# A change to a kernel

A Trainium2 kernel in raw Bass. Each change is traced through the code before it is run; then its result is given, and at the end why.

## The inputs

From the reference program:

~~~python
kernel_name = 'mk_decoder_preln_d2_seqx_r8_05be36'
~~~

The reference program's inputs, by name, type and shape:

~~~text
x: float32 [16, 64, 256]
ctx_1024: float32 [16, 64, 128]
mask_BxS2_bf1: bool [16, 64]
L0_attn_W_in: float32 [1280, 256]
L0_attn_W_dt: float32 [512, 128]
L0_attn_b_dt: float32 [512]
L0_attn_conv_w: float32 [512, 1, 4]
L0_attn_conv_b: float32 [512]
L0_attn_A_log: float32 [512, 16]
L0_attn_D_param: float32 [512]
L0_attn_W_out: float32 [256, 512]
L0_xattn_Wq: float32 [256, 2048]
L0_xattn_Wk: float32 [128, 2048]
L0_xattn_Wv: float32 [128, 2048]
L0_xattn_Wo: float32 [2048, 256]
L0_xattn_gq: float32 [128]
L0_xattn_gk: float32 [128]
L0_ffn_w_router: float32 [2, 256]
L0_ffn_w_fc: float32 [2, 1024, 256]
L0_ffn_w_proj: float32 [2, 256, 1024]
L1_attn_Wqkv: float32 [768, 256]
L1_attn_b_qkv: float32 [768]
L1_attn_Wout: float32 [256, 256]
L1_attn_b_out: float32 [256]
L1_xattn_Wq: float32 [256, 2048]
L1_xattn_Wk: float32 [128, 1024]
L1_xattn_Wv: float32 [128, 1024]
L1_xattn_Wo: float32 [2048, 256]
L1_ffn_w_gate: float32 [1024, 256]
L1_ffn_w_up: float32 [1024, 256]
L1_ffn_w_down: float32 [256, 1024]
~~~

## The kernel

This version passes the check below. Parts that the changes do not touch are left out, as marked.

~~~python
from contextlib import ExitStack
import concourse.bass as bass
from concourse import mybir
F32 = mybir.dt.float32
BF16 = mybir.dt.bfloat16
U8 = mybir.dt.uint8
ALU = mybir.AluOpType
ACT = mybir.ActivationFunctionType
AX = mybir.AxisListType
B, S, D = 16, 64, 256
TOK = B * S
NT = TOK // 128
KH = D // 128
HALF = TOK // 2
EPS = 1e-5
DI, DXB, DST, DCONV, DTR = 512, 64, 16, 4, 128
NK = DI // 128
CD, HD, NH = 128, 128, 16
NKV = 8
HID = 1024
HB = HID // 128
HDS = D // NH
M_X, M_B, M_C, M_DT = DI, 2 * DI, 2 * DI + DXB, 3 * DI + DXB
M_COLS = M_DT + DTR
MAGIC = 1.5 * 2.0 ** 23
NEG = -1e30
QSCALE = float(HD) ** -0.5
LOG1P_SPLIT = 2.0 ** -8
class Counted:
    def __init__(self, sem):
        self.sem, self.n = sem, 0
    def on(self, ins):
        ins.then_inc(self.sem, 1)
        self.n += 1
        return ins
def work_turns(order):
    seen, turns = {"act": 0, "dve": 0}, {}
    for w, (job, by) in enumerate(order):
        seen[by] += 1
        turns[job] = (w, by, seen[by])
    return turns
def program(nc, io, out):
    ctx = ExitStack()
    with ctx:
        def sb(name, shape, dt=F32):
            return ctx.enter_context(nc.sbuf_tensor(name, shape, dt))
        sems = {}
        def sem(name):
            if name not in sems:
                sems[name] = ctx.enter_context(nc.semaphore(name))
            return sems[name]
# ... lines 52 to 65 left out
        head_mask = sb("head_mask", [128, 8])
        a_log = sb("a_log", [128, NK, DST])
        mpar = sb("mpar", [128, NK, 8])
        qkb = sb("qkb", [128, 4])
        ps = ctx.enter_context(nc.psum_tensor("ps", [128, 8, 512], F32))
# ... lines 71 to 92 left out
        m_wdt = view("B", 14, [DI])
        m_wout = view("B", 16, [NK, D])
        m_sb = view("B", 20, [2, TOK], BF16, 96)
        m_sc = [view("B", 24 + 8 * i, [4, TOK], BF16, 96) for i in range(2)]
# ... lines 97 to 105 left out
        m_hc = [view("C", 24 + 4 * i, [TOK]) for i in range(2)]
        m_u = view("C", 32, [NK, TOK])
        m_delta = [view("C", 48 + 4 * i, [B, S]) for i in range(2)]
        m_du = view("C", 56, [TOK])
# ... lines 110 to 166 left out
        def tiles2(a):
            return ps[:, a, :].rearrange("p (t n) -> p t n", t=2)
        def pair(a):
            return ps[:, a:a + 2, :].rearrange("p a n -> p (a n)")
        def spread(col8):
            return col8.unsqueeze(2).to_broadcast([128, NT, S])
        def proj_no(what, k):
            if what == "low rank":
                return 1
            if k == 0 and what != "z":
                return {"B": 2, "dt": 3, "C": 4, "u": 5}[what]
            if what == "z":
                return 9 + 4 * k if k < NK - 1 else 6 + 4 * k
            return 5 + 4 * (k - 1) + {"dt": 1, "u": 2, "C": 3}[what]
        def hc_done(eng, u):
            eng.wait_ge(sem("m_hc_even" if u % 2 == 0 else "m_hc_odd"), u // 2 + 1)
        PROJ_PAIR = {"u": 4, "C": 6, "dt": 0, "B": 2}
        def proj_pair(what, k):
            return PROJ_PAIR[what] if k == 0 and what != "z" else 6
        def head_order(layer):
            order = [(("wvo", i, 0), "dve") for i in range(NH // 2)]
# ... lines 188 to 201 left out
        TURNS = [work_turns(head_order(0)), work_turns(head_order(1))]
        block = ctx.enter_context(nc.Block())
        @block.sync
        def _(sp):
            def load(dst, src, name):
                sp.dma_start(dst, src).then_inc(sem(name), 16)
# ... lines 208 to 223 left out
            def stack_c(k):
                for part in range(3):
                    for a in range(4):
                        load(m_sc[k % 2][32 * part:32 * part + 32, a, :], m_part[part][32 * a:32 * a + 32, :],
                             "ld_sc")
# ... lines 229 to 237 left out
            load(ctxn[:, :, :], io["ctxn"], "ld_x0")
            for k in range(1, NK):
                sp.wait_ge(sem("m_parts"), k + 1)
                if k >= 2:
                    hc_done(sp, DST * (k - 1) - 2)
                    hc_done(sp, DST * (k - 1) - 1)
                stack_c(k)
            sp.wait_ge(sem("m_delta"), NK)
            sp.wait_ge(sem("m_u"), NK)
            load(wq, io["x0_wq"], "ld_x0")
            load(wk, io["x0_wk"], "ld_x0")
# ... lines 249 to 269 left out
        def _(pool):
            step = Counted(sem("pool_step"))
            def after(ins):
                step.on(ins)
                pool.wait_ge(step.sem, step.n)
# ... lines 275 to 287 left out
            def last_part(k):
                pool.wait_ge(sem("m_r1"), k + 1)
                pool.wait_ge(sem("m_p1"), k + 1)
                pool.tensor_tensor(m_part[2], m_rest, m_part[1], ALU.subtract).then_inc(sem("m_parts"), 1)
# ... lines 292 to 295 left out
            last_part(0)
            for u in range(1, NK * DST, 2):
                k, n = u // DST, u % DST
                pool.wait_ge(sem("m_scan"), u + 1)
                pool.wait_ge(sem("m_cs"), u // 2 + 1)
                if u >= 2:
                    pool.wait_ge(sem("m_y"), u - 1)
                pool.tensor_tensor(m_hc[1], m_cs, m_h[1], ALU.mult).then_inc(sem("m_hc_odd"), 1)
                if k < NK - 1:
                    if n in (3, 5, 7):
                        cubic(k + 1, (n - 3) // 2)
# ... lines 307 to 320 left out
        def _(act):
            step = Counted(sem("act_step"))
            def after(ins):
                step.on(ins)
                act.wait_ge(step.sem, step.n)
            def norm_rows(ln, transposed=True):
                for g in range(4):
                    act.wait_ge(sem("ln_var"), 4 * ln + g + 1)
                    r = rstd[:, 2 * g:2 * g + 2]
                    after(act.activation(r, mv[:, 2 * g:2 * g + 2, 1], ACT.Ln, bias=eps_col))
                    act.activation(r, r, ACT.Exp, scale=-0.5).then_inc(sem("ln_rstd"), 1)
                if transposed:
                    for g in range(4):
                        act.wait_ge(sem("ln_tr"), 4 * ln + g + 1)
                        act.activation(xnT[:, :, 256 * g:256 * g + 256], tiles2(g), ACT.Copy)\
                            .then_inc(sem("ln_T"), 1)
            def exp_tables():
                act.preload_act_table_set("natural_log_exp_and_others")
# ... lines 339 to 343 left out
            def done(what, k):
                act.wait_ge(sem("m_proj"), proj_no(what, k))
                return pair(proj_pair(what, k))
            def part0(k):
                src = done("C", k)
                if k >= 1:
                    act.wait_ge(sem("ld_sc"), 192 * k)
                act.activation(m_part[0], src, ACT.Copy).then_inc(sem("m_p0"), 1)
            def part1(k):
                act.wait_ge(sem("m_r1"), k + 1)
                act.activation(m_part[1], m_rest, ACT.Copy).then_inc(sem("m_p1"), 1)
            def step_in(k):
                src = done("dt", k)
                if k == 0:
                    act.wait_ge(sem("m_b2"), 1)
                else:
                    act.wait_ge(sem("m_delta"), k)
                act.activation(m_dtx, src, ACT.Identity, bias=mpar[:, k, 7:8])
                act.activation(m_e, src, ACT.Abs, bias=mpar[:, k, 7:8]).then_inc(sem("m_ax"), 1)
            def step_log(k):
                act.wait_ge(sem("m_ax"), k + 1)
                after(act.activation(m_e, m_e, ACT.Exp, scale=-1.0))
                act.activation(m_ln, m_e, ACT.Ln, bias=one_col).then_inc(sem("m_ln"), 1)
            def tap0(k):
                act.activation(m_acc, done("u", k), ACT.Copy, scale=mpar[:, k, DCONV - 1:DCONV])\
                    .then_inc(sem("m_tap0"), 1)
            def channels(k):
                act.wait_ge(sem("m_conv"), k + 1)
                act.activation(m_u[:, k, :], m_acc, ACT.Silu, bias=mpar[:, k, 4:5]).then_inc(sem("m_u"), 1)
# ... lines 373 to 383 left out
            exp_tables()
            for u in range(NK * DST):
                k, n = u // DST, u % DST
                if n == 0:
                    act.wait_ge(sem("m_delta"), k + 1)
# ... lines 389 to 392 left out
                if n % 2:
# ... lines 394 to 396 left out
                    act.activation(m_cs, pair(2), ACT.Copy).then_inc(sem("m_cs"), 1)
                if k < NK - 1:
                    if n == 2:
                        step_in(k + 1)
# ... lines 401 to 406 left out
                    if n == 12:
                        part1(k + 1)
                    if n == DST - 1:
                        channels(k + 1)
                if n == DST - 1:
                    z = done("z", k)
                    act.wait_ge(sem("m_yg"), k)
                    if k < NK - 1:
                        act.wait_ge(sem("m_delta"), k + 2)
                    act.activation(m_zs, z, ACT.Silu).then_inc(sem("m_zs"), 1)
                    exp_tables()
            def cross(layer):
                turns, tag = TURNS[layer], f"x{layer}"
                filled, freed = sem(tag + "_filled"), sem(tag + "_free_act")
                def bank(job):
                    w = turns[job][0]
                    act.wait_ge(filled, w + 1)
                    return ps[:, 6 + w % 2, :]
# ... lines 425 to 429 left out
                def exps(i):
                    act.wait_ge(sem(tag + "_shift"), i + 1)
                    act.activation(sm_e, sm_t, ACT.Exp).then_inc(sem(tag + "_exp"), 1)
                def queries(h):
                    for c in range(2):
                        b = bank(("q", h, c))
                        if layer == 0:
                            act.activation(q_sq[:, c * HALF:c * HALF + HALF], b, ACT.Square)
                            a = h % 2 * TOK + c * HALF
                            act.activation(q_T[:, a:a + HALF], b, ACT.Copy).then_inc(freed, 1)
                        else:
                            dst = q_T.rearrange("p (b a q) -> p b a q", a=2, q=S)[:, 8 * c:8 * c + 8, h % 2, :]
                            act.activation(dst, b.rearrange("p (b q) -> p b q", q=S), ACT.Copy).then_inc(freed, 1)
                def keys(h):
                    if h >= 1:
                        act.wait_ge(sem("x0_kT"), 2 * h)
                    for c in range(2):
                        cs = slice(c * HALF, c * HALF + HALF)
                        b = bank(("k", h, c))
                        act.activation(k_sq[:, cs], b, ACT.Square)
                        act.activation(k_gain[:, cs], b, ACT.Copy, scale=g_col).then_inc(freed, 1)
# ... lines 451 to 465 left out
                for i in range(NH // 2 + 1):
                    for a in range(2):
                        h = 2 * i + a
                        if h < NH:
                            queries(h)
                        if i >= 1 and a == 0:
                            exps(i - 1)
                        if h < NH and layer == 0:
                            keys(h)
                            norms(h)
# ... lines 476 to 486 left out
            act.wait_ge(sem("f_ld"), 1)
            act.activation(small[:, 24:32], small[:, 16:24], ACT.Exp, scale=-1.0).then_inc(sem("f_e"), 1)
            for n in range(4 * HB):
                act.wait_ge(sem("f_leaky"), n + 1)
                if n >= 4:
                    act.wait_ge(sem("f_pr"), n - 3)
                act.activation(f_act[n % 4], f_leaky[n % 2], ACT.Square).then_inc(sem("f_act"), 1)
            norm_rows(3)
            for n in range(8):
                act.wait_ge(sem("a_proj"), n + 1)
                dst = (a_q if n < 4 else a_k)[:, n // 2 % 2, HALF * (n % 2):HALF * (n % 2) + HALF]
                act.activation(dst, ps[:, 4 + n % 4, :], ACT.Identity, bias=qkb[:, n // 2:n // 2 + 1])\
                    .then_inc(sem("a_qk"), 1)
            for i in range(NH + 2):
                if i < NH:
                    act.wait_ge(sem("a_shift"), i + 1)
                    act.activation(a_e[i % 2], a_t[i % 2], ACT.Exp).then_inc(sem("a_exp"), 1)
                if i >= 2:
                    act.wait_ge(sem("a_tr"), i - 1)
                    act.activation(a_pT, ps[:, 5, :].rearrange("p (a b) -> p a b", a=4), ACT.Copy)\
                        .then_inc(sem("a_pT"), 1)
            for g in range(4):
                act.wait_ge(sem("a_otr"), g + 1)
                act.activation(a_oT[:, :, 256 * g:256 * g + 256], tiles2(4 + g), ACT.Copy)\
                    .then_inc(sem("a_oT"), 1)
            norm_rows(4)
            cross(1)
            norm_rows(5, transposed=False)
            act.preload_act_table(ACT.Silu)
            def inputs(g):
                act.wait_ge(sem("t_xtr"), g + 1)
                act.activation(t_xqT[:, :, HALF * g:HALF * g + HALF],
                               ps[:, 7, :].bitcast(BF16).rearrange("p (k n) -> p k n", k=KH), ACT.Copy)\
                    .then_inc(sem("t_xT"), 1)
            inputs(0)
            for t in range(NT + 2):
                if t >= 2:
                    act.wait_ge(sem("t_htr"), t - 1)
                    act.activation(t_hqT, ps[:, 4, :].bitcast(BF16).rearrange("p (k n) -> p k n", k=HB),
                                   ACT.Copy).then_inc(sem("t_hT"), 1)
                if t < NT:
                    act.wait_ge(sem("t_gu"), 2 * t + 1)
                    act.wait_ge(sem("t_sc"), t // 4 + 1)
                    if t >= 2:
                        act.wait_ge(sem("t_prod"), t - 1)
                    act.activation(t_gate[t % 2], pair(0), ACT.Silu, scale=small[:, 56 + t:57 + t])\
                        .then_inc(sem("t_gate"), 1)
                if t == 0:
                    inputs(1)
                if 1 <= t <= NT:
                    act.wait_ge(sem("t_hr"), t)
                    if t >= 3:
                        act.wait_ge(sem("t_htr"), t - 2)
                    act.activation(t_hq[(t - 1) % 2], t_r[(t - 1) % 2], ACT.Identity, bias=magic_col)\
                        .then_inc(sem("t_hq"), 1)
        @block.tensor
        def _(pe):
            def norm_rows(ln):
                for g in range(4):
                    pe.wait_ge(sem("ln_xn"), 8 * ln + 2 * g + 2)
                    for k in range(KH):
                        for a in range(2):
                            last = pe.transpose(tiles2(g)[:, k, 128 * a:128 * a + 128],
                                                xn[:, 2 * g + a, 128 * k:128 * k + 128], ident[:, :])
                    last.then_inc(sem("ln_tr"), 1)
                pe.wait_ge(sem("ln_T"), 4 * ln + 4)
            pe.wait_ge(sem("ld_ident"), 16)
            norm_rows(0)
            pe.wait_ge(sem("ld_m"), 32)
            def project(pair_at, lhs, rows=128, rhs=None, halves=KH, cs=(0, 1)):
                for c in cs:
                    for k in range(halves):
                        last = pe.matmul(ps[0:rows, pair_at + c, :], lhs(k),
                                         (rhs if rhs is not None else xnT[:, k, :])[:, c * HALF:c * HALF + HALF],
                                         start=(k == 0), stop=(k == halves - 1))
                if cs[-1] == 1:
                    last.then_inc(sem("m_proj"), 1)
            def steps(k):
                project(proj_pair("dt", k), lambda _: m_wdt[:, 128 * k:128 * k + 128], 128, m_dtl, 1)
            def columns(what, k, cs=(0, 1)):
                a = {"u": M_X, "C": M_C, "z": 0}[what] + 128 * k
                project(proj_pair(what, k), lambda kh: m_win[:, kh, a:a + 128], cs=cs)
            project(0, lambda k: m_win[:, k, M_DT:M_COLS])
            pe.wait_ge(sem("ld_mx"), 16)
            project(2, lambda k: m_win[:, k, M_B:M_C], 64)
            pe.wait_ge(sem("m_dtl"), 1)
            steps(0)
            columns("C", 0)
            columns("u", 0)
            def put_b(u):
                if u == 0:
                    pe.wait_ge(sem("m_ax"), 1)
                    pe.wait_ge(sem("ld_sb"), 96)
                    pe.wait_ge(sem("ld_const"), 112)
                else:
                    pe.wait_ge(sem("m_dbu"), u)
                for c in range(2):
                    last = pe.matmul(ps[:, c, :], sel_b[:, u % 32, :], m_sb[:, u // 32, c * HALF:c * HALF + HALF],
                                     start=True, stop=True)
                last.then_inc(sem("m_b"), 1)
            def put_c(u):
                k, n = u // DST, u % DST
                if u == 0:
                    pe.wait_ge(sem("mb_r1"), 1)
                else:
                    if u % 2:
                        hc_done(pe, u - 1)
                    else:
                        pe.wait_ge(sem("m_cs"), u // 2)
                if n == 0:
                    pe.wait_ge(sem("ld_sc"), 192 * (k + 1))
                for c in range(2):
                    last = pe.matmul(ps[:, 2 + c, :], sel_c[:, n % 4, :],
                                     m_sc[k % 2][:, n // 4, c * HALF:c * HALF + HALF], start=True, stop=True)
                last.then_inc(sem("m_c"), 1)
            def add_state(u, c):
                k, n = u // DST, u % DST
                hc_done(pe, u)
                if u == 0:
                    pe.wait_ge(sem("m_conv"), 1)
                elif n == 0:
                    pe.wait_ge(sem("m_yd"), k)
                last = pe.matmul(ps[:, 4 + c, :], ident[:, :], m_hc[n % 2][:, c * HALF:c * HALF + HALF],
                                 start=(n == 0), stop=(n == DST - 1))
                if c == 1:
                    last.then_inc(sem("m_y"), 1)
            put_b(0)
            for u in range(NK * DST):
                k, n = u // DST, u % DST
                put_c(u)
                if u >= 1:
                    add_state(u - 1, 0)
                if u + 1 < NK * DST:
                    put_b(u + 1)
                if u >= 1:
                    add_state(u - 1, 1)
                if k < NK - 1:
                    if n == 1:
                        if k == 0:
                            pe.wait_ge(sem("m_r1"), 1)
                        else:
                            pe.wait_ge(sem("m_zs"), k)
                        steps(k + 1)
                    if n in (3, 4):
                        pe.wait_ge(sem("m_ax"), k + 2)
                        columns("u", k + 1, (n - 3,))
                    if n in (7, 9):
                        pe.wait_ge(sem("m_conv"), k + 2)
                        columns("C", k + 1, ((n - 7) // 2,))
                if n in (12, 14):
                    pe.wait_ge(sem("ld_mz"), 16)
                    if k < NK - 1:
                        pe.wait_ge(sem("m_r1"), k + 2)
                    else:
                        pe.wait_ge(sem("m_zs"), k)
                    columns("z", k, ((n - 12) // 2,))
            add_state(NK * DST - 1, 0)
            add_state(NK * DST - 1, 1)
            pe.wait_ge(sem("m_yg"), NK)
            pe.wait_ge(sem("ld_mo"), 16)
            for t in range(NT):
                for k in range(NK):
                    last = pe.matmul(tiles2(t // 2)[:, t % 2, :], m_u[:, k, 128 * t:128 * t + 128], m_wout[:, k, :],
                                     start=(k == 0), stop=(k == NK - 1))
                last.then_inc(sem("m_out"), 1)
            def cross(layer):
                turns, tag = TURNS[layer], f"x{layer}"
                by_turn = {w: (by, n) for w, by, n in turns.values()}
                pe.wait_ge(sem("ld_" + tag), 96 if layer == 0 else 64)
                def bank(job):
                    w = turns[job][0]
                    if w >= 2:
                        by, n = by_turn[w - 2]
                        pe.wait_ge(sem(f"{tag}_free_{by}"), n)
                    return ps[:, 6 + w % 2, :]
                filled = sem(tag + "_filled")
                wv_h, wo_h = (wvT, wo) if layer == 0 else (wvT1, wo1)
                for i in range(NH // 2):
                    b = bank(("wvo", i, 0))
                    for a in range(2):
                        h = 2 * i + a
                        last = pe.matmul(b[:, 256 * a:256 * a + 256], wv_h[:, h if layer == 0 else h // 2, :],
                                         wo_h[:, h, :], start=True, stop=True)
                    last.then_inc(filled, 1)
                if layer == 1:
                    for i in range(NH // 2):
                        b = bank(("wqk", i, 0))
                        for a in range(2):
                            for k in range(KH):
                                c = (2 * a + k) * 128
                                last = pe.matmul(b[:, c:c + 128], wqT1[:, 2 * i + a, 128 * k:128 * k + 128],
                                                 wkT1[:, i, :], start=True, stop=True)
                        last.then_inc(filled, 1)
                def queries(h):
                    for c in range(2):
                        b = bank(("q", h, c))
                        for k in range(KH):
                            w = wq[:, k, HD * h:HD * h + HD] if layer == 0 else wqk[:, h, k, :]
                            last = pe.matmul(b, w, xnT[:, k, c * HALF:c * HALF + HALF],
                                             start=(k == 0), stop=(k == KH - 1))
                        last.then_inc(filled, 1)
                def keys(h):
                    for c in range(2):
                        b = bank(("k", h, c))
                        pe.matmul(b, wk[:, HD * h:HD * h + HD], ctxT[:, c * HALF:c * HALF + HALF],
                                  start=True, stop=True).then_inc(filled, 1)
                def norms(h):
                    for c in range(2):
                        b = bank(("ss", h, c))
                        pe.wait_ge(sem("x0_free_act"), turns[("k", h, c)][2])
                        pe.matmul(b, ones[:, :], k_sq[:, c * HALF:c * HALF + HALF],
                                  start=True, stop=True).then_inc(filled, 1)
                    b = bank(("qn", h, 0))
                    for t in range(NT):
                        last = pe.matmul(b[:, t:t + 1], q_sq[:, 128 * t:128 * t + 128], ones[:, 0:1],
                                         start=True, stop=True)
                    last.then_inc(filled, 1)
                def scores(i):
                    pe.wait_ge(sem(tag + "_free_act"), turns[("q", 2 * i + 1, 1)][2])
                    if i >= 1:
                        pe.wait_ge(sem(tag + "_t"), i)
                    if layer == 0:
                        for a in range(2):
                            pe.wait_ge(sem("x0_kT"), 2 * (2 * i + a) + 2)
                            for b in range(B):
                                q = a * TOK + S * b
                                last = pe.matmul(ps[64 * (b % 2):64 * (b % 2) + 64, 4 + a,
                                                    S * (b // 2):S * (b // 2) + S],
                                                 q_T[:, q:q + S], k_T[a][:, S * b:S * b + S], start=True, stop=True)
                    else:
                        for b in range(B):
                            j, r, s = b // 4, b // 2 % 2, b % 2
                            c = S * (4 * j + 2 * s + r)
                            last = pe.matmul(pair(4)[:, c:c + S], q_T[:, 128 * b:128 * b + 128],
                                             ctxT[:, S * b:S * b + S], start=True, stop=True)
                    last.then_inc(sem(tag + "_s"), 1)
                def turn_probs(i):
                    pe.wait_ge(sem(tag + "_p"), i + 1)
                    for a in range(2):
                        b = bank(("pT", i, a))
                        for m in range(4):
                            c = 8 * a + 2 * m
                            last = pe.transpose(b[:, 128 * m:128 * m + 128],
                                                sm_t[:, c:c + 2, :].rearrange("p a b -> p (a b)"), ident[:, :])
                        last.then_inc(filled, 1)
                def context(i):
                    pe.wait_ge(sem(tag + "_free_dve"), turns[("pT", i, 1)][2])
                    for n in range(4):
                        b = bank(("o", i, n)).rearrange("p (a m q) -> p a m q", a=2, m=4)
                        r, jh = n % 2, n // 2
                        for m in range(4):
                            js = 4 * jh + m
                            if layer == 0:
                                mov = p_T[64 * r:64 * r + 64, :, S * js:S * js + S]
                            else:
                                mov = p_T.rearrange("p c (m a q) -> p (c m) a q", a=2, q=S)[64 * r:64 * r + 64, js]
                            last = pe.matmul(b[:, :, m, :], ctxn[64 * r:64 * r + 64, js, :], mov,
                                             start=True, stop=True)
                        last.then_inc(filled, 1)
                def project_out(i, half):
                    for t in range(4 * half, 4 * half + 4):
                        if t % 2 == 0:
                            pe.wait_ge(sem(tag + "_free_act"), turns[("o", i, 3)][2])
                        for a in range(2):
                            last = pe.matmul(tiles2(t // 2)[:, t % 2, :], o_T[:, a, 128 * t:128 * t + 128],
                                             wvo[:, 2 * i + a, :], start=(i == 0 and a == 0 and t % 2 == 0),
                                             stop=(i == NH // 2 - 1 and a == 1), skip_group_check=True)
                        if t % 2 and i == NH // 2 - 1:
                            last.then_inc(sem(tag + "_out"), 1)
                for i in range(NH // 2 + 2):
                    for a in range(2):
                        h = 2 * i + a
                        if h < NH:
                            queries(h)
                            if layer == 0:
                                keys(h)
                        if i >= 2:
                            project_out(i - 2, a)
                        if h < NH and layer == 0:
                            norms(h)
                    if 1 <= i <= NH // 2:
                        turn_probs(i - 1)
                    if i < NH // 2:
                        scores(i)
                    if 1 <= i <= NH // 2:
                        context(i - 1)
            norm_rows(1)
            cross(0)
# ... lines 775 to 781 left out
            def hidden(n):
                c, e, hb = n // (2 * HB), n // HB % 2, n % HB
                if n == 3:
                    pe.wait_ge(sem("f_diff"), 1)
                if n >= 4:
                    pe.wait_ge(sem("f_leaky"), n - 3)
                for k in range(KH):
                    last = pe.matmul(ps[:, 4 + n % 4, :], f_fc[:, k, HID * e + 128 * hb:HID * e + 128 * hb + 128],
                                     xnT[:, k, c * HALF:c * HALF + HALF], start=(k == 0), stop=(k == KH - 1))
                last.then_inc(sem("f_h"), 1)
            def expert_out(n):
                e, hb = n // HB % 2, n % HB
                pe.wait_ge(sem("f_act"), n + 1)
                if n >= 2 * HB and hb == 0:
                    pe.wait_ge(sem("f_x"), n // HB - 1)
                for t in range(4):
                    last = pe.matmul(tiles2(2 * e + t // 2)[:, t % 2, :], f_act[n % 4][:, 128 * t:128 * t + 128],
                                     f_proj[:, HB * e + hb, :], start=(hb == 0 and t % 2 == 0),
                                     stop=(hb == HB - 1), skip_group_check=True)
                last.then_inc(sem("f_pr"), 1)
# ... lines 802 to 877 left out
            def inputs(g):
                pe.wait_ge(sem("t_xq"), g + 1)
                if g == 1:
                    pe.wait_ge(sem("t_xT"), 1)
                xt = ps[:, 7, :].bitcast(BF16).rearrange("p (k n) -> p k n", k=KH)
                for k in range(KH):
                    for t in range(4):
                        last = pe.transpose(xt[:, k, 128 * t:128 * t + 128],
                                            t_xq[:, 4 * g + t, 128 * k:128 * k + 128], identb[:, :])
                last.then_inc(sem("t_xtr"), 1)
            inputs(0)
            pe.wait_ge(sem("t_wq"), 3)
            for t in range(NT + 2):
                if t >= 2:
                    pe.wait_ge(sem("t_hq"), t - 1)
                    ht = ps[:, 4, :].bitcast(BF16)
                    for k in range(HB):
                        last = pe.transpose(ht[:, 128 * k:128 * k + 128], t_hq[t % 2][:, 128 * k:128 * k + 128],
                                            identb[:, :])
                    last.then_inc(sem("t_htr"), 1)
                if t < NT:
                    pe.wait_ge(sem("t_xT"), t // 4 + 1)
                    for o, w in ((0, t_gate_q), (2, t_up_q)):
                        if t >= 1:
                            pe.wait_ge(sem("t_gate" if o == 0 else "t_prod"), t)
                        for c in range(2):
                            for k in range(KH):
                                last = pe.matmul(ps[:, o + c, :], t_xqT[:, k, 128 * t:128 * t + 128],
                                                 w[:, k, 512 * c:512 * c + 512], start=(k == 0), stop=(k == KH - 1))
                        last.then_inc(sem("t_gu"), 1)
                if t == 0:
                    inputs(1)
                if t >= 2:
                    pe.wait_ge(sem("t_hT"), t - 1)
                    if t >= 4:
                        pe.wait_ge(sem("y_done"), t - 3)
                    for k in range(HB):
                        last = pe.matmul(ps[:, 5 + t % 2, 0:D], t_hqT[:, k, :], t_down_q[:, k, :],
                                         start=(k == 0), stop=(k == HB - 1))
                    last.then_inc(sem("t_dn"), 1)
        @block.vector
        def _(dve):
            step = Counted(sem("dve_step"))
            def after(ins):
                step.on(ins)
                dve.wait_ge(step.sem, step.n)
            def norm_rows(ln, ready=None):
                def scale(g):
                    dve.wait_ge(sem("ln_rstd"), 4 * ln + g + 1)
                    for t in (2 * g, 2 * g + 1):
                        dve.tensor_scalar(xn[:, t, :], x[:, t, :], mv[:, t, 0:1], rstd[:, t:t + 1],
                                          ALU.subtract, ALU.mult).then_inc(sem("ln_xn"), 1)
                for g in range(4):
                    if ln == 0:
                        dve.wait_ge(sem(f"ld_rows{g}"), 16)
                    if ready is not None:
                        dve.wait_ge(ready[0], ready[1][g])
                        after(dve.tensor_tensor(x[:, 2 * g:2 * g + 2, :], tiles2(g), x[:, 2 * g:2 * g + 2, :],
                                                ALU.add))
                    for t in (2 * g, 2 * g + 1):
                        last = dve.bn_stats(stats[:, t, :], x[:, t, :])
                    after(last)
                    for t in (2 * g, 2 * g + 1):
                        last = dve.bn_aggr(mv[:, t, :], stats[:, t, :])
                    last.then_inc(sem("ln_var"), 1)
                    if g >= 1:
                        scale(g - 1)
                scale(3)
            dve.memset(eps_col, EPS)
            dve.memset(magic_col, -MAGIC)
            dve.memset(one_col, 1.0).then_inc(sem("ready"), 1)
            norm_rows(0)
            for i in range(2):
                after(dve.memset(m_da[i][:, :, 0:1], 0.0))
            dve.wait_ge(sem("ld_par"), 32)
            dve.tensor_scalar(mpar[:, :, 7:8], mpar[:, :, 6:7], 2.0, None, ALU.mult).then_inc(sem("m_b2"), 1)
            dve.wait_ge(sem("m_aexp"), 1)
            after(dve.tensor_scalar(a_log[:, :, :], a_log[:, :, :], -1.0, None, ALU.mult))
            def done(what, k):
                dve.wait_ge(sem("m_proj"), proj_no(what, k))
                return pair(proj_pair(what, k))
            def rest_of(k):
                dve.wait_ge(sem("m_p0"), k + 1)
                if k:
                    dve.wait_ge(sem("m_parts"), k)
                dve.tensor_tensor(m_rest, done("C", k), m_part[0], ALU.subtract).then_inc(sem("m_r1"), 1)
            def convolve(k):
                src = done("u", k)
                raw = src.rearrange("p (b t) -> p b t", t=S)
                acc = m_acc.rearrange("p (b t) -> p b t", t=S)
                dve.wait_ge(sem("m_tap0"), k + 1)
                for lag in range(1, DCONV):
                    ins = dve.scalar_tensor_tensor(out=acc[:, :, lag:], in0=raw[:, :, :S - lag],
                                                   scalar=mpar[:, k, DCONV - 1 - lag:DCONV - lag],
                                                   in1=acc[:, :, lag:], op0=ALU.mult, op1=ALU.add)
                    if lag < DCONV - 1:
                        after(ins)
                ins.then_inc(sem("m_conv"), 1)
            def softplus(k):
                dve.wait_ge(sem("m_ln"), k + 1)
                if k == 0:
                    poly, below = m_zs, m_below0
                    after(dve.tensor_scalar(poly, m_e, 1.0 / 3.0, -0.5, ALU.mult, ALU.add))
                    after(dve.tensor_tensor(poly, poly, m_e, ALU.mult))
                    dve.scalar_tensor_tensor(out=poly, in0=poly, scalar=1.0, in1=m_e, op0=ALU.add, op1=ALU.mult)
                    after(dve.tensor_scalar(below, m_e, LOG1P_SPLIT, None, ALU.is_lt))
                else:
                    poly, below = m_zs, m_below
                    dve.wait_ge(sem("m_poly"), k)
                after(dve.copy_predicated(m_ln, below.bitcast(mybir.dt.uint32), poly))
                if k >= 2:
                    dve.wait_ge(sem("m_da"), DST * (k - 1))
                dve.scalar_tensor_tensor(out=m_delta[k % 2].rearrange("p b t -> p (b t)"), in0=m_dtx, scalar=0.0,
                                         in1=m_ln, op0=ALU.max, op1=ALU.add).then_inc(sem("m_delta"), 1)
            def finish_block(k):
                dve.wait_ge(sem("m_y"), DST * (k + 1))
                dve.scalar_tensor_tensor(out=m_u[:, k, :], in0=m_u[:, k, :], scalar=mpar[:, k, 5:6], in1=pair(4),
                                         op0=ALU.mult, op1=ALU.add).then_inc(sem("m_yd"), 1)
                dve.wait_ge(sem("m_yd"), k + 1)
                dve.wait_ge(sem("m_zs"), k + 1)
                dve.tensor_tensor(m_u[:, k, :], m_u[:, k, :], m_zs, ALU.mult).then_inc(sem("m_yg"), 1)
            dve.wait_ge(sem("mb_p0"), 1)
            dve.tensor_tensor(mb_rest[0:64], done("B", 0)[0:64], mb_part[0][0:64], ALU.subtract)\
                .then_inc(sem("mb_r1"), 1)
            rest_of(0)
            softplus(0)
            convolve(0)
            for u in range(NK * DST):
                k, n = u // DST, u % DST
                if n == 0:
                    dve.wait_ge(sem("m_u"), k + 1)
                    dve.wait_ge(sem("m_delta"), k + 1)
                    after(dve.tensor_tensor(m_du, m_delta[k % 2].rearrange("p b t -> p (b t)"), m_u[:, k, :],
                                            ALU.mult))
                dve.wait_ge(sem("m_b"), u + 1)
                dve.tensor_tensor(m_dbu[n % 2], pair(0), m_du, ALU.mult).then_inc(sem("m_dbu"), 1)
                dve.wait_ge(sem("m_dbu"), u + 1)
                dve.wait_ge(sem("m_da"), u + 1)
                if u >= 2:
                    hc_done(dve, u - 2)
                dve.tensor_tensor_scan(m_h[n % 2], m_da[n % 2].rearrange("p b t -> p (b t)"), m_dbu[n % 2], 0.0,
                                       ALU.mult, ALU.add).then_inc(sem("m_scan"), 1)
                if n == 0 and k:
                    finish_block(k - 1)
                if n % 2 == 0:
                    dve.wait_ge(sem("m_scan"), u + 1)
                    dve.wait_ge(sem("m_c"), u + 1)
                    if u >= 2:
                        dve.wait_ge(sem("m_y"), u - 1)
                    dve.tensor_tensor(m_hc[0], pair(2), m_h[0], ALU.mult).then_inc(sem("m_hc_even"), 1)
                if k < NK - 1:
                    if n == 5:
                        convolve(k + 1)
                    if n == 9:
                        softplus(k + 1)
                    if n == 11:
                        rest_of(k + 1)
            finish_block(NK - 1)
            def cross(layer):
                turns, tag = TURNS[layer], f"x{layer}"
                filled, freed = sem(tag + "_filled"), sem(tag + "_free_dve")
                def bank(job):
                    w = turns[job][0]
                    dve.wait_ge(filled, w + 1)
                    return ps[:, 6 + w % 2, :]
                for i in range(NH // 2):
                    b = bank(("wvo", i, 0))
                    dve.tensor_copy(wvo[:, 2 * i:2 * i + 2, :], b.rearrange("p (a n) -> p a n", a=2)).then_inc(freed, 1)
                top, den = small[:, 128:144], small[:, 144:160]
                def over_keys(col16):
                    return col16.unsqueeze(2).to_broadcast([128, B, S])
                def shift(i):
                    s = pair(4).rearrange("p (a b) -> p a b", b=S)
                    dve.wait_ge(sem(tag + "_s"), i + 1)
                    if layer == 0:
                        dve.wait_ge(sem("x0_rq"), 2 * i + 2)
                        ins = dve.tensor_tensor(sm_t, s, over_keys(small[:, 112:128]), ALU.mult)
                    else:
                        ins = dve.scalar_tensor_tensor(out=sm_t, in0=s, scalar=QSCALE, in1=mask_add,
                                                       op0=ALU.mult, op1=ALU.add)
                    ins.then_inc(sem(tag + "_t"), 1)
                    dve.wait_ge(sem(tag + "_t"), i + 1)
                    after(dve.tensor_reduce(top, sm_t, AX.X, ALU.max))
                    dve.tensor_tensor(sm_t, sm_t, over_keys(top), ALU.subtract).then_inc(sem(tag + "_shift"), 1)
                def divide(i):
                    dve.wait_ge(sem(tag + "_exp"), i + 1)
                    if layer == 1:
                        after(dve.tensor_tensor(sm_e, sm_e, mask_f, ALU.mult))
                    after(dve.tensor_reduce(den, sm_e, AX.X, ALU.add))
                    if layer == 1:
                        after(dve.tensor_scalar(den, den, 1e-30, None, ALU.max))
                    after(dve.reciprocal(den, den))
                    dve.tensor_tensor(sm_t, sm_e, over_keys(den), ALU.mult).then_inc(sem(tag + "_p"), 1)
                for i in range(NH // 2 + 1):
                    if i >= 1:
                        shift(i - 1)
                        divide(i - 1)
                    if i < NH // 2 and layer == 0:
                        for a in range(2):
                            for c in range(2):
                                cs = slice(c * HALF, c * HALF + HALF)
                                dve.wait_ge(sem("x0_rk"), 2 * (2 * i + a) + c + 1)
                                dve.tensor_tensor(k_T[a][:, cs], k_gain[:, cs], k_rn[:, cs], ALU.mult)\
                                    .then_inc(sem("x0_kT"), 1)
                    if i >= 1:
                        for a in range(2):
                            dve.tensor_copy(p_T[:, a, :], bank(("pT", i - 1, a))).then_inc(freed, 1)
            norm_rows(1, (sem("m_out"), [2, 4, 6, 8]))
            dve.wait_ge(sem("ld_const"), 112)
            after(dve.tensor_tensor(g_col, gq_col, gk_col, ALU.mult))
            dve.tensor_scalar(g_col, g_col, QSCALE, None, ALU.mult).then_inc(sem("x0_g"), 1)
            cross(0)
            norm_rows(2, (sem("x0_out"), [1, 2, 3, 4]))
            lg = ps[:, 7, 0:2 * NT].rearrange("p (t e) -> p t e", e=2)
            dlt, mag, pick = small[:, 8:16], small[:, 16:24], small[:, 32:40]
            w_e = [small[:, 80:88], small[:, 88:96]]
            dve.wait_ge(sem("f_logit"), 1)
            after(dve.tensor_copy(dlt, lg[:, :, 0]))
            dve.tensor_tensor(dlt, dlt, lg[:, :, 1], ALU.subtract).then_inc(sem("f_diff"), 1)
            dve.wait_ge(sem("f_diff"), 1)
            after(dve.tensor_scalar(mag, dlt, -1.0, None, ALU.mult))
            dve.tensor_tensor(mag, mag, dlt, ALU.max).then_inc(sem("f_ld"), 1)
            after(dve.tensor_scalar(pick, dlt, 0.0, None, ALU.is_ge))
            dve.wait_ge(sem("f_e"), 1)
            after(dve.tensor_scalar(small[:, 24:32], small[:, 24:32], 1.0, None, ALU.add))
            after(dve.reciprocal(small[:, 24:32], small[:, 24:32]))
            after(dve.tensor_tensor(w_e[0], small[:, 24:32], pick, ALU.mult))
            after(dve.tensor_tensor(w_e[1], small[:, 24:32], w_e[0], ALU.subtract))
            for n in range(4 * HB):
                h = ps[:, 4 + n % 4, :]
                dve.wait_ge(sem("f_h"), n + 1)
                after(dve.tensor_scalar(f_neg[n % 2], h, 0.0, -0.5, ALU.min, ALU.mult))
                if n >= 2:
                    dve.wait_ge(sem("f_act"), n - 1)
                dve.tensor_tensor(f_leaky[n % 2], h, f_neg[n % 2], ALU.add).then_inc(sem("f_leaky"), 1)
                for m in ([n - 3] if n % HB == 3 and n > 3 else []) + ([n] if n == 4 * HB - 1 else []):
                    done = m // HB if m != n else 4
                    c, e = (done - 1) // 2, (done - 1) % 2
                    dve.wait_ge(sem("f_pr"), HB * done)
                    for t in range(4):
                        tt = 4 * c + t
                        ins = dve.scalar_tensor_tensor(out=x[:, tt, :], in0=tiles2(2 * e + t // 2)[:, t % 2, :],
                                                       scalar=w_e[e][:, tt:tt + 1], in1=x[:, tt, :],
                                                       op0=ALU.mult, op1=ALU.add)
                        if t == 3:
                            ins.then_inc(sem("f_x"), 1)
                            dve.wait_ge(sem("f_x"), done)
            norm_rows(3)
            dve.wait_ge(sem("ld_a"), 80)
            for j in range(4):
                dve.wait_ge(sem("a_vproj"), j + 1)
                dve.tensor_tensor(a_v[:, 2 * j:2 * j + 2, :], tiles2(j),
                                  a_bv.unsqueeze(1).to_broadcast([128, 2, D]), ALU.add).then_inc(sem("a_v"), 1)
            for t in range(NT):
                ins = dve.tensor_tensor(x[:, t, :], x[:, t, :], a_bo, ALU.add)
            after(ins)
            tops = [small[:, 56:64], small[:, 64:72]]
            dens2 = [small[:, 72:80], small[:, 80:88]]
            def a_divide(h):
                dve.wait_ge(sem("a_exp"), h + 1)
                e, dens = a_e[h % 2], dens2[h % 2]
                after(dve.tensor_reduce(dens, e, AX.X, ALU.add))
                after(dve.reciprocal(dens, dens))
                dve.tensor_tensor(e, e, spread(dens), ALU.mult).then_inc(sem("a_p"), 1)
            for h in range(NH):
                s = ps[:, 4 + 2 * (h % 2), :].rearrange("p (a b) -> p a b", b=S)
                t = a_t[h % 2]
                dve.wait_ge(sem("a_s"), h + 1)
                dve.scalar_tensor_tensor(out=t, in0=s, scalar=float(HDS) ** -0.5,
                                         in1=a_bias[:, h, :].unsqueeze(1).to_broadcast([128, NT, S]),
                                         op0=ALU.mult, op1=ALU.add).then_inc(sem("a_t"), 1)
                dve.wait_ge(sem("a_t"), h + 1)
                after(dve.tensor_reduce(tops[h % 2], t, AX.X, ALU.max))
                if h >= 2:
                    dve.wait_ge(sem("a_tr"), h - 1)
                dve.tensor_tensor(t, t, spread(tops[h % 2]), ALU.subtract).then_inc(sem("a_shift"), 1)
                if h >= 1:
                    a_divide(h - 1)
            a_divide(NH - 1)
            for g in range(4):
                r, j0 = g // 2, 2 * (g % 2)
# ... lines 1159 to 1218 left out
def layouts(i):
    import numpy as np
    def kparts(a):
        return a.reshape(-1, 128, a.shape[1]).transpose(1, 0, 2)
    def heads(a, n):
        return a.reshape(n, 128, a.shape[1]).transpose(1, 0, 2)
    w = i["L0_attn_W_in"]
    cut = np.cumsum([DI, DXB, DXB, DI])
    z, xb, bm, cm, dt = np.split(w, cut, axis=0)
    cm = cm.reshape(NK, 8, 4, 4, D).transpose(0, 2, 1, 3, 4).reshape(DI, D)
    xb = np.broadcast_to(xb.reshape(NK, 1, 16, D), (NK, 8, 16, D)).reshape(DI, D)
    win = np.concatenate([z, xb, bm, cm, dt], axis=0).T
    def chan(a):
        return a.reshape(NK, 128, -1).transpose(1, 0, 2)
    zero = np.zeros((DI, 1), np.float32)
    mpar = np.concatenate([i["L0_attn_conv_w"].reshape(DI, DCONV), i["L0_attn_conv_b"][:, None],
# ... lines 1235 to 1272 left out
def kernel(**inputs):
# ... lines 1274 to 1278 left out
    for name, a in layouts({k: np.asarray(v) for k, v in inputs.items()}).items():
        arrays[f"in_{name}"] = a
        io[name] = nc.dram_tensor(f"in_{name}", a.shape, mybir.dt.from_np(a.dtype), kind="ExternalInput").ap()
    out = nc.dram_tensor("out_x", (128, NT, D), F32, kind="ExternalOutput").ap()
# ... lines 1283 to 1286 left out
~~~

## The check

Each version is built for the chip and then run in the instruction-level simulator with its race detector on. The run must end, and the outputs must be finite and agree with the reference within bounds. A version can fail by a data race, a semaphore race, a deadlock, NaN or inf, wrong values, a read of memory that it has not written, or a refusal by the build. The simulator fills memory that was never written with NaN and refuses most reads of bytes that still belong to an earlier tile.

## Change 1, to the kernel above

~~~diff
--- before.py
+++ after.py
@@ -614,12 +614,12 @@
             for u in range(NK * DST):
                 k, n = u // DST, u % DST
                 put_c(u)
-                if u >= 1:
-                    add_state(u - 1, 0)
+                if u >= 2:
+                    add_state(u - 2, 0)
                 if u + 1 < NK * DST:
                     put_b(u + 1)
-                if u >= 1:
-                    add_state(u - 1, 1)
+                if u >= 2:
+                    add_state(u - 2, 1)
                 if k < NK - 1:
                     if n == 1:
                         if k == 0:
@@ -640,8 +640,9 @@
                     else:
                         pe.wait_ge(sem("m_zs"), k)
                     columns("z", k, ((n - 12) // 2,))
-            add_state(NK * DST - 1, 0)
-            add_state(NK * DST - 1, 1)
+            for u in (NK * DST - 2, NK * DST - 1):
+                add_state(u, 0)
+                add_state(u, 1)
             pe.wait_ge(sem("m_yg"), NK)
             pe.wait_ge(sem("ld_mo"), 16)
             for t in range(NT):
@@ -1017,14 +1018,14 @@
                     hc_done(dve, u - 2)
                 dve.tensor_tensor_scan(m_h[n % 2], m_da[n % 2].rearrange("p b t -> p (b t)"), m_dbu[n % 2], 0.0,
                                        ALU.mult, ALU.add).then_inc(sem("m_scan"), 1)
-                if n == 0 and k:
-                    finish_block(k - 1)
                 if n % 2 == 0:
                     dve.wait_ge(sem("m_scan"), u + 1)
                     dve.wait_ge(sem("m_c"), u + 1)
                     if u >= 2:
                         dve.wait_ge(sem("m_y"), u - 1)
                     dve.tensor_tensor(m_hc[0], pair(2), m_h[0], ALU.mult).then_inc(sem("m_hc_even"), 1)
+                if n == 1 and k:
+                    finish_block(k - 1)
                 if k < NK - 1:
                     if n == 5:
                         convolve(k + 1)
~~~

### Trace

1. The diff, in order.
 - PE state loop: `add_state(u - 1, c)` becomes `add_state(u - 2, c)` under `u >= 2`. It touches PSUM banks 4 and 5, `m_hc[0/1]`, `m_y`, and the waits on `m_hc_even`/`m_hc_odd`, `m_conv`, `m_yd`.
 - PE tail: states 62 and 63 are both added after the loop instead of 63 alone.
 - DVE loop: `finish_block(k - 1)` moves from n == 0, before the even product, to n == 1, after the scan. It touches `m_u[:, k-1]`, `pair(4)`, `m_zs`, `m_yd`, `m_yg`.

2. Is every state still added once and in order? Trip 0 and trip 1 add nothing; trip 2 adds state 0; trip 34 adds 32; trip 63 adds 61; the tail adds 62 and 63. That is 64 additions. `start=(n == 0)` and `stop=(n == DST - 1)` are computed from the state's own u, so block k still opens at state 16k and closes at 16k+15. `m_y` reaches v when state v-1 is complete, and both halves of a state precede its increment. The count is unchanged.

3. Can the even product on DVE starve? At even u DVE waits `m_y >= u - 1`, which is state u-2. PE now adds that state within trip u rather than trip u-1. First case, u = 2: `put_c(2)` waits `m_cs >= 1`, the ACT copy for state 1, which needs C of trip 1; that trip's `put_c(1)` needs the even product of state 0, for which no `m_y` wait exists. Then `add_state(0, 0)` needs that product and `m_conv >= 1`, already given. Next `put_b(3)` waits `m_dbu >= 3`: `dve.tensor_tensor(m_dbu[n % 2], ...)` at step 2 stands before the product. So PE passes, `add_state(0, 1)` gives `m_y` = 1, and DVE proceeds. The key is that the dbu of a step precedes its `m_y` wait.

4. Pool for odd u waits `m_y >= u - 1`. At u = 3 that is state 1, added in PE trip 3. `put_c(3)` needs even product 2, then `hc_done` of state 1 needs Pool's own earlier product, and `put_b(4)` needs dbu 3. DVE's dbu 3 itself waits only for `m_b >= 4`, issued by PE at trip 2 before `add_state(0, 1)`. No return edge to Pool's product 3. At u = 63 Pool needs state 61, which is trip 63; there `put_b` is skipped. This chain terminates as well.

5. Does the block boundary lock? Take k = 1. DVE step 16 performs dbu, scan, and the even product with `m_y >= 15` (state 14, PE trip 16). `put_b(17)` in that trip needs dbu 16 only. DVE step 17 performs dbu 17 and scan 17 (which waits on product 15 from Pool, itself needing `m_y >= 14`, state 13, trip 15). Then `finish_block(0)` waits `m_y >= 16`, state 15, PE trip 17. That trip requires: `put_c(17)` on even product 16, done; `hc_done(15)`, done; `put_b(18)` on `m_dbu >= 18`, already produced at step 17 ahead of the finish. So `m_y` becomes 16 and DVE continues.

6. Had the finish stayed at n == 0, it would wait on trip 17, whose `put_c(17)` wants the even product of step 16 standing behind it. The move past that product to n == 1 is therefore what removes this cycle; the two hunks fit.

7. Does state 16 overwrite banks 4 and 5 before the block sum is read? It is added in PE trip 18, guarded by `elif n == 0: pe.wait_ge(sem("m_yd"), k)`, with n and k of the added state, so `m_yd >= 1`. That increment comes from the instruction reading `pair(4)`. No PSUM conflict, and state 15 was complete by `m_y >= 16`. Waiting for `m_yd` at trip 18, PE has already issued `put_b(18)` and `m_y` = 16, so DVE is not held. For k = 3 the same: state 48 at trip 50 waits `m_yd >= 3`, given at step 49.

8. Might the deeper lag let `m_hc` be overwritten while PE reads it? The two slots are n % 2; writing state u frees state u-2, and both writers wait `m_y >= u - 1`, exactly completion of u-2. Closed. `hc_done` waits remain monotone with one writer per semaphore, so no increment is ambiguous.

9. Do other PE waits inside the trip close a loop? At n == 1, `m_zs >= k` comes from ACT at the last step of block k-1, which waits `m_yg >= k-1` and `m_delta >= k+1`, both from inside block k-1 on DVE. At trip 17, these lines stand after `add_state(15, 1)` anyway. At n = 3, 4 the `m_ax` wait follows `steps(k+1)`. DVE `convolve(k+1)` at n = 5 depends on the u columns of PE trip n = 4, whose additions concern state n = 2, already produced. `softplus` at 9 and `rest_of` at 11 similarly use trips 7 to 9. ACT at n == 15 waits `m_yg >= k`, given at step 16k+1.

10. Was something else relying on the early `m_conv` wait in trip 1? `steps(1)` writes pair 6, guarded by `m_r1 >= 1`, after C of block 0 was read. `m_conv >= 1` still precedes the first write to banks 4 and 5, where u was projected.

11. `m_zs` is shared: the finish reads it at step 16k+1, and ACT overwrites it after `m_yg >= k`. The body of `cubic`, which starts at Pool n == 3, is left out. Pool's n == 3 waits `m_scan >= 16k+4`, a scan issued after the moved finish, so the move leaves the finish ahead of that gate in DVE's queue; any explicit `m_yg` wait is unseen. The printed lines show no inversion.

12. Tail: `finish_block(3)` waits `m_y >= 64`, state 63, now the second tail addition; both need only products 62 and 63. Product 62 waits state 60 (trip 62), 63 waits state 61 (trip 63). The output matmuls reuse banks 0 to 3 after `m_yg >= 4`, which follows state 63, hence the C copy and product 62 behind it. Operands and shapes are unchanged, so no new legality question arises.

13. Weighing: no fault was met. The riskiest access is the opening matmul of each block into banks 4 and 5 against the later read in `finish_block`; the `m_yd` wait in `add_state` closes it, and the dbu-before-finish order keeps it live. The only residue is the unprinted `cubic`. The forecast is a pass.

Verdict before the run: it passes the check (chance of passing: 90 in 100).

### Result

The version passed the check.

## Why change 1 passed

A near version deadlocked:

~~~text
DeadlockException: Deadlock detected!
simulate(): machine quiescent with 34 timeline(s) still parked — deadlock:
  core 0 I-110: parked on SemWait { wait: SyncWait { sync_type: semaphore, id: 113, ant_name: Some("m_parts"), wait_mode: sem_ge_imm, wait_value: Some(3), wait_reg: None }, receive_overhead_ns: 0 }
  core 0 I-2029: parked on SemWait { wait: SyncWait { sync_type: semaphore, id: 116, ant_name: Some("m_hc_even"), wait_mode: sem_ge_imm, wait_value: Some(9), wait_reg: None }, receive_overhead_ns: 29 }
[cut]
~~~

From that version to this one:

~~~diff
--- before.py
+++ after.py
@@ -1019,6 +1019,4 @@
                 dve.tensor_tensor_scan(m_h[n % 2], m_da[n % 2].rearrange("p b t -> p (b t)"), m_dbu[n % 2], 0.0,
                                        ALU.mult, ALU.add).then_inc(sem("m_scan"), 1)
-                if n == 0 and k:
-                    finish_block(k - 1)
                 if n % 2 == 0:
                     dve.wait_ge(sem("m_scan"), u + 1)
@@ -1027,4 +1025,6 @@
                         dve.wait_ge(sem("m_y"), u - 1)
                     dve.tensor_tensor(m_hc[0], pair(2), m_h[0], ALU.mult).then_inc(sem("m_hc_even"), 1)
+                if n == 1 and k:
+                    finish_block(k - 1)
                 if k < NK - 1:
                     if n == 5:
~~~

The change could most easily have broken at a block boundary. `finish_block(k - 1)` waits `m_y >= 16k`, and PE now adds state 16k-1 only in trip 16k+1, behind `put_c(16k + 1)`, which begins with `hc_done(pe, u - 1)`: the even product of step 16k.

With the finish under `if n == 0 and k:`, ahead of that product in DVE's queue, DVE waits for `m_y` = 16 while PE waits for the product of state 16. The near version's message fits: I-2029 is parked on `m_hc_even` >= 9, and `hc_done(eng, 16)` asks for 16 // 2 + 1 = 9. The printed part does not name DVE's partner wait; it is likely `m_y` >= 16. The `m_parts` >= 3 wait is the sync queue at k = 2, held up downstream.

Below the product and under `if n == 1 and k:`, the finish waits on PE trip 17, whose needs DVE has already issued: product 16, and dbu 17 for `put_b(18)`. State 16 opens banks 4 and 5 only after `pe.wait_ge(sem("m_yd"), k)`.

The rule is from the code: on an in-order queue, nothing a wait depends on may stand behind it. The original lag of one added state 15 in trip 16, before `put_c(17)`, so n == 0 was safe there.

The trace in hindsight. Steps 5 and 6 decided it; step 6 predicted the near version's cycle exactly: trip 17, whose `put_c(17)` wants the even product of step 16.

Step 12's "both need only products 62 and 63" is right for the semaphore waits of the two tail additions; beyond them there is only PE's own queue order, state 61 in trip 63 and then 62 ahead of 63.

Step 9 is false where it says that `softplus` at 9 uses trips 7 to 9. `softplus(k + 1)` waits `m_ln`, which goes back through `step_log` and `step_in` to `steps(k + 1)` in the trip with n == 1, and `m_poly`; of the two, only `rest_of` uses the C columns of the trips with n == 7 and 9. The trip that `m_ln` goes back to is an earlier one, whose additions come before `steps(k + 1)`, so the finding stands for that wait.

Step 11 left the body of `cubic` unseen; the pass settles in the simulator that no race was reported on `m_zs`, not the chip. Counts recomputed and right: 64 additions; `m_y` 15 at step 16, 16 in trip 17; `m_yd` >= 3 at trip 50; `m_dbu` >= 18.

To carry over. When an accumulation on one in-order queue is delayed by a trip, recheck each wait on its completion count elsewhere: whatever the later trip needs first from the waiting engine must be issued ahead of that wait on the waiting engine's queue.
